# A change to a kernel

A Trainium2 kernel in Tile. Each change is traced through the code before it is run; then its result is given, and at the end why.

## The inputs

From the reference program:

~~~python
kernel_name = 'mk_conv_attn_hybrid_d2_conv_nhwc128_65abf6'
~~~

The reference program's inputs, by name, type and shape:

~~~text
x: float32 [16, 56, 56, 128]
L0_conv_w_qkv: float32 [128, 384]
L0_conv_pos_emb: float32 [13, 13]
L0_conv_w_out: float32 [128, 128]
L0_conv_b_out: float32 [128]
L1_attn_W: float32 [384, 128]
L1_attn_b: float32 [384]
L1_ffn_W: float32 [128, 128]
L1_ffn_V: float32 [128, 128]
L1_ffn_gamma: float32 [128]
L1_ffn_beta: float32 [128]
~~~

## The kernel

This version passes the check below. Parts that the changes do not touch are left out, as marked.

~~~python
import heapq
from contextlib import ExitStack
import concourse.bass as bass
import concourse.tile as tile
from concourse import mybir
from concourse.masks import make_identity
from concourse._compat import with_exitstack
F32 = mybir.dt.float32
AF = mybir.ActivationFunctionType
ALU = mybir.AluOpType
AX = mybir.AxisListType
WS = 7
DISP = 3
NEG = -1e30
HEADS, HD = 4, 32
ROW_PIECES = ((0, 3, 48), (48, 51, 5), (53, 0, 3))
U_ORDER = (7, 0, 1, 2, 3, 4, 5, 6)
KB = 8
WARM = 16
TOL2 = 2.0 ** -38
class Buf:
    def __init__(self, tag):
        self.tag = tag
        self.users = 0
        self.place = None
class Step:
    def __init__(self, engine, cost, rank, emit, after, takes, drops, lag):
        self.engine, self.cost, self.rank, self.emit = engine, cost, rank, emit
        self.takes, self.drops, self.lag = takes, drops, lag
        self.then = []
        self.missing = 0
        for a in after:
            if a is not None:
                a.then.append(self)
                self.missing += 1
class Plan:
    HOP = 0.3
    def __init__(self, bufs):
        self.left = {tag: list(range(n)) for tag, n in bufs.items()}
        self.steps = []
    def step(self, engine, cost, rank, emit, after=(), takes=(), drops=(), lag=None):
        s = Step(engine, cost, rank, emit, after, takes, drops, lag)
        for d in drops:
            d.users += 1
        self.steps.append(s)
        return s
    def emit(self):
        ready = {}
        events = []
        n = 0
        busy = {}
        done = 0
        def push(t, kind, s):
            nonlocal n
            n += 1
            heapq.heappush(events, (t, n, kind, s))
        for s in self.steps:
            ready.setdefault(s.engine, [])
            busy.setdefault(s.engine, False)
            if not s.missing:
                push(0.0, "ready", s)
        order = []
        while events:
            t = events[0][0]
            while events and events[0][0] <= t:
                _, _, kind, s = heapq.heappop(events)
                if kind == "ready":
                    ready[s.engine].append(s)
                elif kind == "idle":
                    busy[s.engine] = False
                else:
                    for d in s.drops:
                        d.users -= 1
                        if not d.users:
                            self.left[d.tag].append(d.place)
                    for a in s.then:
                        a.missing -= 1
                        if not a.missing:
                            ready[a.engine].append(a)
            for e, steps in ready.items():
                if busy[e]:
                    continue
                best = None
                for s in steps:
                    if (best is None or s.rank < best.rank) and all(
                        self.left[d.tag] for d in s.takes
                    ):
                        best = s
                if best is None:
                    continue
                steps.remove(best)
                for d in best.takes:
                    d.place = self.left[d.tag].pop(0)
                busy[e] = True
                order.append(best)
                best.start = t
                done += 1
                push(t + best.cost, "idle", best)
                lag = best.cost if best.lag is None else best.lag
                push(t + lag + self.HOP, "done", best)
        assert done == len(self.steps), (done, len(self.steps))
        self.span = t
        for s in order:
            s.emit()
@with_exitstack
def tile_conv_attn_hybrid(
    ctx: ExitStack,
    tc: tile.TileContext,
    x: bass.AP,
    w_qkv: bass.AP,
    pos_bias: bass.AP,
    w_out: bass.AP,
    b_out: bass.AP,
    attn_wT: bass.AP,
    attn_b: bass.AP,
    ffn_w: bass.AP,
    ffn_wT: bass.AP,
    ffn_vT: bass.AP,
    gamma: bass.AP,
    beta: bass.AP,
    win_mask: bass.AP,
    causal: bass.AP,
    group_avg: bass.AP,
    out: bass.AP,
):
    nc = tc.nc
    B, H, W, C = x.shape
    P = 128
    T = H * W
    CH = 2 * W
    NCH = T // CH
    G = 4
    NG = NCH // G
    NW = W // WS
    WT = WS * WS
    UT = NW * WT
    NU = H // WS
    const = ctx.enter_context(tc.tile_pool(name="const", bufs=1))
    dram = ctx.enter_context(
        tc.tile_pool(name="dram", bufs=1, space=bass.MemoryType.DRAM)
    )
    NJ = CH // KB
    NQ = B // 4
    Q4 = 4 * NCH
    x3_d = dram.tile([B, H, W, C], F32, name="x3_d")
    xs_d = dram.tile([NJ, P, B, KB, NCH], F32, name="xs_d")
    hold = ctx.enter_context(tc.tile_pool(name="hold", bufs=1))
    xt_bufs = [hold.tile([P, NCH, C], F32, name=f"xt_buf{i}") for i in range(3)]
    xw_bufs = [hold.tile([P, NU, NW, 64], F32, name=f"xw_buf{i}") for i in range(2)]
    def load_pieces(b, xt, c0, c1, engines):
        part = x[b].rearrange("(c r) w ch -> r w c ch", r=2)
        i = 0
        for r in range(2):
            for j, col, n in ROW_PIECES:
                engines[i % len(engines)].dma_start(
                    xt[W * r + j : W * r + j + n, c0:c1], part[r, col : col + n, c0:c1]
                )
                i += 1
    def load_xs(to, m, first, last):
        nc.sync.dma_start(
            to.rearrange("p n c -> p (n c)").rearrange("p (b f) -> p b f", b=B)[
                :, first:last
            ],
            xs_d[m, :, first:last].rearrange("p b k n -> p b (k n)"),
        )
    def load_x3(to, m, first, last):
        nc.sync.dma_start(
            to.rearrange("p u w k -> p (u w k)").rearrange("p (g f) -> p g f", g=NQ)[
                :Q4, first:last
            ],
            x3_d.rearrange("b h w c -> (b h w c)").rearrange(
                "(g q f) -> q g f", g=NQ, q=Q4
            )[:, first:last, KB * C * m : KB * C * (m + 1)],
        )
    FIRST = ((0, G), (G, 2 * G), (2 * G, 4 * G), (4 * G, NCH))
    for c0, c1 in FIRST:
        load_pieces(0, xt_bufs[0], c0, c1, (nc.sync, nc.scalar))
    ident = const.tile([P, P], F32, name="ident")
    make_identity(nc, ident)
    wqkv_sb = const.tile([P, 3 * P], F32, name="wqkv_sb")
    nc.sync.dma_start(wqkv_sb, w_qkv)
    gavg_sb = const.tile([P, P], F32, name="gavg_sb")
    nc.scalar.dma_start(gavg_sb, group_avg)
    wout_sb = const.tile([P, P], F32, name="wout_sb")
    nc.scalar.dma_start(wout_sb, w_out)
    bout_sb = const.tile([CH, C], F32, name="bout_sb")
    nc.scalar.dma_start(bout_sb, b_out.partition_broadcast(CH))
    awT_sb = const.tile([P, 3 * P], F32, name="awT_sb")
    nc.scalar.dma_start(awT_sb, attn_wT)
    bv_sb = const.tile([CH, C], F32, name="bv_sb")
    nc.scalar.dma_start(bv_sb, attn_b[2 * C : 3 * C].partition_broadcast(CH))
    fwT_sb = const.tile([P, P], F32, name="fwT_sb")
    nc.scalar.dma_start(fwT_sb, ffn_wT)
    fvT_sb = const.tile([P, P], F32, name="fvT_sb")
    nc.scalar.dma_start(fvT_sb, ffn_vT)
    gamma_sb = const.tile([P, 1], F32, name="gamma_sb")
    nc.scalar.dma_start(gamma_sb, gamma.unsqueeze(1))
    beta_sb = const.tile([P, 1], F32, name="beta_sb")
    nc.scalar.dma_start(beta_sb, beta.unsqueeze(1))
    causal_sb = const.tile([CH, CH], F32, name="causal_sb")
    nc.scalar.dma_start(causal_sb, causal)
    mhalf = const.tile([P, 1], F32, name="mhalf")
    nc.gpsimd.memset(mhalf, -0.5)
    bqk_sb = const.tile([P, 2], F32, name="bqk_sb")
    nc.scalar.dma_start(bqk_sb, attn_b[0 : 2 * C].rearrange("(i p) -> p i", p=P))
    bqk_neg = const.tile([P, 2], F32, name="bqk_neg")
    nc.vector.tensor_scalar(bqk_neg, bqk_sb, -1.0, None, ALU.mult)
    bqk_one = const.tile([P, 2], F32, name="bqk_one")
    nc.vector.tensor_scalar(bqk_one, bqk_sb, 1.0, None, ALU.add)
    mean_sb = const.tile([P, P], F32, name="mean_sb")
    nc.gpsimd.memset(mean_sb, 1.0 / C)
    awc_sb = const.tile([P, 3 * P], F32, name="awc_sb")
    fwTc_sb = const.tile([P, P], F32, name="fwTc_sb")
    with tc.tile_pool(name="ps_c", bufs=2, space=bass.MemoryType.PSUM) as ps_c:
        for w, to, n in ((awT_sb, awc_sb, 3 * P), (fwT_sb, fwTc_sb, P)):
            pc = ps_c.tile([P, n], F32, tag="c", name=f"pcm_{n}")
            nc.tensor.matmul(pc, mean_sb, w, start=True, stop=True)
            nc.vector.tensor_tensor(to, w, pc, ALU.subtract)
            nc.vector.tensor_scalar(to, to, float(C) ** 0.5, None, ALU.mult)
    wmask_sb = const.tile([P, 2, NW, WT], F32, name="wmask_sb")
    nc.sync.dma_start(wmask_sb, win_mask)
    pb_sb = const.tile([P, WT], F32, name="pb_sb")
    nc.gpsimd.memset(pb_sb, 0.0)
    nc.sync.dma_start(pb_sb[0:WT, :], pos_bias)
    nc.sync.dma_start(pb_sb[64 : 64 + WT, :], pos_bias)
    nc.vector.tensor_tensor(
        wmask_sb.rearrange("p a w k -> p (a w) k"),
        wmask_sb.rearrange("p a w k -> p (a w) k"),
        pb_sb.unsqueeze(1).to_broadcast([P, 2 * NW, WT]),
        ALU.add,
    )
    bst = const.tile([P, B * NG, 6], F32, name="bst")
    with ExitStack() as s1:
        keep = s1.enter_context(tc.tile_pool(name="keep", bufs=1))
        big = s1.enter_context(tc.tile_pool(name="big", bufs=1))
        work = s1.enter_context(tc.tile_pool(name="work", bufs=2))
        small = s1.enter_context(tc.tile_pool(name="small", bufs=4))
        psum = bass.MemoryType.PSUM
        ps_a = s1.enter_context(tc.tile_pool(name="ps_a", bufs=1, space=psum))
        ps_b = s1.enter_context(tc.tile_pool(name="ps_b", bufs=3, space=psum))
        ps_st = s1.enter_context(tc.tile_pool(name="ps_st", bufs=1, space=psum))
        BK = 512
        NQ2 = 64 + WT
        pairs = []
        for i in range(2):
            pair = ps_a.tile([P, 2, BK], F32, name=f"pair{i}")
            nc.vector.memset(pair, 0.0)
            pairs.append(pair)
        p_bufs = []
        for i in range(2):
            pb = keep.tile([P, 2, NW, 64], F32, name=f"p_buf{i}")
            nc.gpsimd.memset(pb, 0.0)
            p_bufs.append(pb)
        q_bufs = []
        for i in range(2):
            qb = keep.tile([P, UT], F32, name=f"q_buf{i}")
            q_bufs.append(qb)
        v_bufs = []
        for i in range(2):
            vb = keep.tile([CH, G, C + 1], F32, name=f"v_buf{i}")
            nc.gpsimd.memset(vb, 1.0)
            v_bufs.append(vb)
        for xb in xw_bufs:
            nc.gpsimd.memset(xb, 0.0)
        plan = Plan(
            {
                "a": 2,
                "b": 3,
                "xt": 3,
                "oT": 2,
                "xw": 2,
                "xsT": 2,
                "kT": 2,
                "v": 2,
                "s": 2,
                "pT": 1,
                "xn": 2,
                "xnT": 2,
                "xfT": 1,
                "r": 2,
                "f0": 2,
                "f1": 2,
                "k": 2,
                "A": 2,
            }
        )
        SLOT = 13.0
        def load(b, rank):
            t = {}
            buf = Buf("xt")
            def emit():
                t["xt"] = xt_bufs[buf.place][:CH]
                if b:
                    load_pieces(b, t["xt"], 0, NCH, (nc.sync,))
            s = plan.step("SP", 1.0, rank, emit, takes=[buf], lag=30.0 if b else 2.0)
            if b:
                return t, buf, [s] * NG
            parts = []
            for (c0, c1), lag in zip(FIRST, (4.0, 6.0, 9.0, 12.0), strict=True):
                p = plan.step("SP", 0.1, rank, lambda: None, [s], lag=lag)
                parts += [p] * ((c1 - c0) // G)
            return t, buf, parts
        def transpose_group(pt, xg):
            for cc in range(G):
                nc.tensor.transpose(pt[:, cc, :], xg[:, cc, :], ident[:CH, :CH])
        def turned(b, t, loaded, xw_buf, rank):
            o = {}
            turns, copies = [], []
            R = 2 * G
            stats = []
            o["st"] = None
            for g in range(NG):
                bt = Buf("b")
                rk = rank + SLOT * 6.0 * g / NG
                def turn(g=g):
                    o[g] = ps_b.tile([P, G, CH], F32, tag="b", name=f"ptx_{b}_{g}")
                    transpose_group(o[g], t["xt"][:, G * g : G * (g + 1), :])
                def copy(g=g):
                    xw = o["xw"] = xw_bufs[xw_buf.place]
                    rows = o[g].rearrange("p c (r w j) -> p (c r) w j", r=2, w=NW)
                    y = R * g
                    while y < R * (g + 1):
                        u, i = divmod((y - DISP) % H, WS)
                        n = min(WS - i, R * (g + 1) - y)
                        dst = xw[:, u, :, 0:WT].rearrange("p w (i j) -> p i w j", i=WS)
                        nc.scalar.copy(
                            dst[:, i : i + n], rows[:, y - R * g : y - R * g + n]
                        )
                        y += n
                def stat(g=g):
                    if o["st"] is None:
                        o["st"] = small.tile(
                            [P, NG, 6], F32, tag="gst", name=f"gst_{b}", bufs=2
                        )
                    nc.vector.bn_stats(
                        o["st"][:, g, :], o[g].rearrange("p c t -> p (c t)")
                    )
                pe = plan.step(
                    "PE",
                    0.4,
                    rk,
                    turn,
                    [loaded[g]],
                    takes=[bt] if g else [bt, xw_buf],
                )
                cp = plan.step("ACT", 0.75, rk, copy, [pe], drops=[bt])
                stats.append(plan.step("DVE", 0.63, rk, stat, [pe], drops=[bt]))
                turns.append(pe)
                copies.append(cp)
            rk = rank + SLOT * 6.0
            bg, bv, bb = Buf("b"), Buf("b"), Buf("b")
            def mean():
                o["mv"] = small.tile([P, 2], F32, tag="mv", name=f"mv_{b}", bufs=2)
                nc.vector.bn_aggr(o["mv"], o["st"].rearrange("p g s -> p (g s)"))
            def group_mean():
                o["pg"] = ps_b.tile([P, 1], F32, tag="b", name=f"pgm_{b}")
                nc.tensor.matmul(o["pg"], gavg_sb, o["mv"][:, 0:1], start=True, stop=True)
            def spread():
                o["gm"] = small.tile([P, 1], F32, tag="gm", name=f"gm_{b}", bufs=2)
                nc.vector.tensor_copy(o["gm"], o["pg"])
                d = small.tile([P, 1], F32, tag="gd", name=f"gd_{b}", bufs=2)
                nc.vector.tensor_scalar(d, o["pg"], o["mv"][:, 0:1], None, ALU.subtract)
                o["q"] = small.tile([P, 1], F32, tag="gq", name=f"gq_{b}", bufs=2)
                nc.vector.tensor_scalar(
                    o["q"], d, d, o["mv"][:, 1:2], ALU.mult, ALU.add
                )
            def group_var():
                o["pv"] = ps_b.tile([P, 1], F32, tag="b", name=f"pgv_{b}")
                nc.tensor.matmul(o["pv"], gavg_sb, o["q"], start=True, stop=True)
            def eps():
                o["ve"] = small.tile([P, 1], F32, tag="gve", name=f"gve_{b}", bufs=2)
                nc.vector.tensor_scalar(o["ve"], o["pv"], 1e-5, None, ALU.add)
            def root():
                o["rs"] = small.tile([P, 1], F32, tag="grs", name=f"grs_{b}", bufs=2)
                nc.gpsimd.tensor_tensor(o["rs"], o["ve"], mhalf, ALU.pow)
            def weights():
                o["ws"] = work.tile([P, 3 * P], F32, tag="ws", name=f"ws_{b}")
                nc.scalar.activation(o["ws"], wqkv_sb, AF.Copy, scale=o["rs"])
            def shift():
                o["pb"] = ps_b.tile([P, 3], F32, tag="b", name=f"pgb_{b}")
                for i in range(3):
                    nc.tensor.matmul(
                        o["pb"][:, i : i + 1],
                        o["ws"][:, i * P : (i + 1) * P],
                        o["gm"],
                        start=True,
                        stop=True,
                    )
            def biases():
                bias = small.tile([P, 3], F32, tag="gbias", name=f"gbias_{b}", bufs=2)
                o["bias"] = bias
                nc.vector.tensor_scalar(
                    bias[:, 0:1], o["pb"][:, 0:1], -(HD**-0.5), None, ALU.mult
                )
                nc.vector.tensor_scalar(
                    bias[:, 1:3], o["pb"][:, 1:3], -1.0, None, ALU.mult
                )
            s = plan.step("DVE", 0.4, rk, mean, stats)
            s = plan.step("PE", 0.1, rk, group_mean, [s], takes=[bg])
            s = plan.step("DVE", 0.7, rk, spread, [s], drops=[bg])
            s = plan.step("PE", 0.1, rk, group_var, [s], takes=[bv])
            s = plan.step("DVE", 0.2, rk, eps, [s], drops=[bv])
            s = plan.step("POOL", 0.6, rk, root, [s])
            ws = plan.step("ACT", 0.62, rk, weights, [s])
            s = plan.step("PE", 0.4, rk, shift, [ws], takes=[bb])
            s = plan.step("DVE", 0.35, rk, biases, [s], drops=[bb])
            return o, turns, [*copies, ws, s]
        def row_parts(u):
            y0 = WS * u + DISP
            if y0 + WS <= H:
                return ((0, y0, WS),)
            return ((0, y0, H - y0), (H - y0, 0, WS - (H - y0)))
        last_turn = [None, None]
        last_score = [None, None]
        def window_row(b, u, i, o, t, normed, xw_buf, oT_buf, rank):
# ... lines 416 to 423 left out
            def proj(j, key):
                xk = o["xw"][:, u, :, 0:WT]
                d[key] = ps_b.tile([P, NW, WT], F32, tag="b", name=f"{key}_{n}")
                nc.tensor.matmul(
                    d[key], o["ws"][:, j * P : (j + 1) * P], xk, start=True, stop=True
                )
            def q_out():
                nc.scalar.activation(
                    qT,
                    d["pq"].rearrange("p w k -> p (w k)"),
                    AF.Identity,
                    bias=o["bias"][:, 0:1],
                    scale=HD**-0.5,
                )
            def k_out():
                d["kT"] = work.tile([P, UT], F32, tag="kT", name=f"kT_{n}")
                nc.scalar.activation(
                    d["kT"],
                    d["pk"].rearrange("p w k -> p (w k)"),
                    AF.Identity,
                    bias=o["bias"][:, 1:2],
                )
            def values():
                d["pv"] = ps_b.tile([P, NW // 2, P], F32, tag="b", name=f"pv_{n}")
                for w2 in range(NW // 2):
                    nc.tensor.matmul(
                        d["pv"][:, w2, :],
                        o["xw"][:, u, 2 * w2 : 2 * w2 + 2, :].rearrange(
                            "p w k -> p (w k)"
                        ),
                        o["ws"][:, 2 * P : 3 * P],
                        start=True,
                        stop=True,
                    )
            def v_out():
                d["v"] = work.tile([P, NW // 2, P], F32, tag="v", name=f"v_{n}")
                nc.scalar.copy(d["v"], d["pv"])
            def scores():
                sc = pairs[asc.place]
                d["sc"] = sc
                for w in range(NW):
                    for hh in range(2):
                        for hp in range(2):
                            r = HD * (2 * hp + hh)
                            nc.tensor.matmul(
                                sc[64 * hh : 64 * hh + WT, hp, w * WT : (w + 1) * WT],
                                qT[r : r + HD, w * WT : (w + 1) * WT],
# ... lines 471 to 474 left out
            def masked():
                d["s"] = work.tile([P, 2, NW, WT], F32, tag="s", name=f"s_{n}")
                mask = wmask_sb[:, 1 if u == NU - 1 else 0]
                nc.vector.tensor_tensor(
                    d["s"].rearrange("p h w k -> p h (w k)"),
                    d["sc"][:, :, 0:UT],
                    mask.rearrange("p w k -> p (w k)")
                    .unsqueeze(1)
                    .to_broadcast([P, 2, UT]),
                    ALU.add,
                )
                d["sf"] = d["s"].rearrange("p h w k -> p (h w) k")
            def maxima():
                d["mx"] = small.tile([P, nb], F32, tag="mx", name=f"mx_{n}")
                nc.vector.tensor_reduce(d["mx"], d["sf"], AX.X, ALU.max)
            def minus():
                nc.gpsimd.tensor_tensor(
                    d["sf"],
                    d["sf"],
                    d["mx"].unsqueeze(2).to_broadcast([P, nb, WT]),
                    ALU.subtract,
                )
            prf = pr.rearrange("p h w k -> p (h w) k")[:, :, 0:WT]
            def expo():
                nc.scalar.activation(prf, d["sf"], AF.Exp)
            def sums():
                d["sm"] = small.tile([P, nb], F32, tag="sm", name=f"sm_{n}")
                nc.vector.tensor_reduce(d["sm"], prf, AX.X, ALU.add)
                d["rc"] = small.tile([P, nb], F32, tag="rc", name=f"rc_{n}")
                nc.vector.reciprocal(d["rc"], d["sm"])
            def scaled():
                nc.gpsimd.tensor_tensor(
                    prf, prf, d["rc"].unsqueeze(2).to_broadcast([P, nb, WT]), ALU.mult
                )
            def turn():
                pt = pairs[apt.place].rearrange("p h (w q) -> p h w q", w=NW // 2)
                d["pt"] = pt
                for hp in range(2):
                    for w2 in range(NW // 2):
                        nc.tensor.transpose(
                            pt[:, hp, w2, 0:NQ2],
                            pr[0:NQ2, hp, 2 * w2 : 2 * w2 + 2, :].rearrange(
                                "p w k -> p (w k)"
                            ),
                            ident[0:NQ2, 0:NQ2],
                        )
            def turn_out():
                d["pT"] = work.tile([P, 2, NW // 2, P], F32, tag="pT", name=f"pT_{n}", bufs=1)
                nc.scalar.copy(d["pT"][..., 0:NQ2], d["pt"][..., 0:NQ2])
            def mix():
                pa = pairs[apa.place]
                d["pa"] = pa
                for w2 in range(NW // 2):
                    for h in range(HEADS):
                        for par in range(2):
                            a = 64 * par
                            nc.tensor.matmul(
                                pa[HD * h : HD * (h + 1), par, w2 * WT : (w2 + 1) * WT],
                                d["v"][a : a + WT, w2, HD * h : HD * (h + 1)],
# ... lines 534 to 539 left out
            def mix_out():
                if "oT" not in t:
                    t["oT"] = big.tile([P, H, W], F32, tag="oT", name=f"oT_{b}", bufs=2)
                rows = t["oT"].rearrange("p y (w q j) -> p q w y j", w=NW // 2, q=2)
                for par in range(2):
                    src = d["pa"][:, par, 0 : UT // 2].rearrange(
                        "p (w i j) -> p w i j", w=NW // 2, i=WS
                    )
                    for i0, y0, m in row_parts(u):
                        nc.scalar.activation(
                            rows[:, par, :, y0 : y0 + m],
                            src[:, :, i0 : i0 + m],
                            AF.Identity,
                            bias=o["bias"][:, 2:3],
                        )
            st = plan.step
            pq = st("PE", 0.7, rank, lambda: proj(0, "pq"), [*normed, last_score[i % 2]], takes=[bq])
            q = st("ACT", 0.6, rank, q_out, [pq], drops=[bq])
# ... lines 558 to 577 left out
        def layer_scale(t, g, d, key, rank, after):
            n = f"{key}{t['b']}_{g}"
            def stats():
                st6 = small.tile([CH, G, 6], F32, tag="lst", name=f"lst_{n}")
                d["st"] = st6
                for cc in range(G):
                    nc.vector.bn_stats(st6[:, cc, :], t["xt"][:, G * g + cc, :])
            def join():
                s6 = d["st"].rearrange("p c s -> p s c")
                dm = small.tile([CH, G], F32, tag="ld", name=f"ld_{n}")
                v = small.tile([CH, G], F32, tag="lv", name=f"lv_{n}")
# ... lines 589 to 593 left out
                d["rs"] = small.tile([CH, G], F32, tag="lrs", name=f"lrs_{n}")
# ... lines 595 to 597 left out
            def scale():
                d["xn"] = work.tile([CH, G, C], F32, tag="xn", name=f"xn_{n}")
                nc.gpsimd.tensor_tensor(
                    d["xn"],
                    t["xt"][:, G * g : G * (g + 1), :],
                    d["rs"].unsqueeze(2).to_broadcast([CH, G, C]),
                    ALU.mult,
                )
            def turn():
                d["pt"] = ps_b.tile([P, G, CH], F32, tag="b", name=f"pt_{n}")
                transpose_group(d["pt"], d["xn"])
            xn, bt = Buf("xn"), Buf("b")
            s = plan.step("DVE", 1.14, rank, stats, after)
            s = plan.step("POOL", 2.2, rank, join, [s])
            sc = plan.step("POOL", 1.04, rank, scale, [s], takes=[xn])
            s = plan.step("PE", 0.4, rank, turn, [sc], takes=[bt], drops=[xn])
            return s, bt, sc
        def token_group(b, g, i, t, turned_x, rows_done, oT_buf, rank):
            n = f"{b}_{g}"
            d, df = {}, {}
            st = plan.step
            v1 = v_bufs[i % 2]
            sl = slice(G * g, G * (g + 1))
            def plus_bias():
                nc.gpsimd.tensor_tensor(
                    t["xt"][:, sl, :],
                    t["xt"][:, sl, :],
                    bout_sb.unsqueeze(1).to_broadcast([CH, G, C]),
                    ALU.add,
                )
            def project():
                d["po"] = ps_b.tile([CH, G, C], F32, tag="b", name=f"po_{n}")
                oTf = t["oT"].rearrange("p y w -> p (y w)")
                for cc in range(G):
                    c = G * g + cc
                    nc.tensor.matmul(
                        d["po"][:, cc, :],
                        oTf[:, c * CH : (c + 1) * CH],
                        wout_sb,
                        start=True,
                        stop=True,
                    )
            def plus_attention():
                nc.vector.tensor_tensor(
                    t["xt"][:, sl, :], d["po"], t["xt"][:, sl, :], ALU.add
                )
# ... lines 644 to 656 left out
            def x_out():
                d["xnT"] = work.tile([P, G, CH], F32, tag="xnT", name=f"xnT_{n}")
                nc.scalar.copy(d["xnT"], d["pt"])
            xnT = Buf("xnT")
            xo = st("ACT", 0.55, rank, x_out, [s], takes=[xnT], drops=[bt])
            def feature(j):
                key = f"f{j}"
                bp, r, f = Buf("b"), Buf("r"), Buf(key)
                def proj():
                    d[f"p{j}"] = ps_b.tile([P, G * CH], F32, tag="b", name=f"pqk{j}_{n}")
                    nc.tensor.matmul(
                        d[f"p{j}"],
                        awc_sb[:, j * P : (j + 1) * P],
                        d["xnT"].rearrange("p c t -> p (c t)"),
                        start=True,
                        stop=True,
                    )
                def relu():
                    d[f"r{j}"] = work.tile([P, G * CH], F32, tag="r", name=f"r{j}_{n}")
                    nc.scalar.activation(
                        d[f"r{j}"],
                        d[f"p{j}"],
                        AF.Relu,
                        bias=bqk_neg[:, j : j + 1],
                        scale=-1.0,
                    )
                def expo():
                    nc.scalar.activation(d[f"r{j}"], d[f"r{j}"], AF.Exp, scale=-1.0)
                def larger():
                    d[key] = work.tile([P, G, CH], F32, tag=key, name=f"{key}_{n}")
                    nc.vector.scalar_tensor_tensor(
                        d[key].rearrange("p c t -> p (c t)"),
                        d[f"p{j}"],
                        bqk_one[:, j : j + 1],
                        d[f"r{j}"],
                        ALU.add,
                        ALU.max,
                    )
# ... lines 695 to 700 left out
            def values():
                d["pv"] = ps_b.tile([CH, G, C], F32, tag="b", name=f"plv_{n}")
                for cc in range(G):
                    nc.tensor.matmul(
                        d["pv"][:, cc, :],
                        d["xnT"][:, cc, :],
                        awc_sb[:, 2 * P : 3 * P],
                        start=True,
                        stop=True,
                    )
            def v_out():
                nc.vector.tensor_tensor(
                    v1[:, :, 0:C],
                    d["pv"],
                    bv_sb.unsqueeze(1).to_broadcast([CH, G, C]),
                    ALU.add,
                )
# ... lines 718 to 720 left out
            def turn_k():
                d["pk"] = ps_b.tile([CH, G, C], F32, tag="b", name=f"ptk_{n}")
                for cc in range(G):
                    nc.tensor.transpose(d["pk"][:, cc, :], d["f1"][:, cc, :], ident)
            def k_out():
                d["k"] = work.tile([CH, G, C], F32, tag="k", name=f"k_{n}")
                nc.scalar.copy(d["k"], d["pk"])
# ... lines 728 to 730 left out
            def products():
                d["pA"] = ps_b.tile([CH, G, CH], F32, tag="b", name=f"pA_{n}")
                for cc in range(G):
                    nc.tensor.matmul(
                        d["pA"][:, cc, :],
                        d["f1"][:, cc, :],
                        d["f0"][:, cc, :],
                        start=True,
                        stop=True,
                    )
            def A_out():
                d["A"] = work.tile([CH, G, CH], F32, tag="A", name=f"A_{n}")
                nc.vector.tensor_tensor(
                    d["A"],
                    d["pA"],
                    causal_sb.unsqueeze(1).to_broadcast([CH, G, CH]),
                    ALU.mult,
                )
# ... lines 749 to 751 left out
            def attend(cc):
                c = G * g + cc
                if cc == 0:
                    d["pn"] = pairs[apn.place][:CH]
                to = d["pn"][:, cc // 2, (C + 1) * (cc % 2) : (C + 1) * (cc % 2 + 1)]
                if c > 0:
                    nc.tensor.matmul(
                        to, d["f0"][:, cc, :], t["state"], start=True, stop=False
                    )
                nc.tensor.matmul(
                    to, d["A"][:, cc, :], v1[:, cc, :], start=c == 0, stop=True
                )
            def gather(cc):
                c = G * g + cc
                if c == 0:
                    t["pd"] = ps_st.tile([P, C + 1], F32, tag="st", name=f"pd_{b}")
                nc.tensor.matmul(
                    t["pd"],
                    d["k"][:, cc, :],
                    v1[:, cc, :],
                    start=c == 0,
                    stop=True,
                    skip_group_check=True,
                )
            def copy_state(cc):
                t["state"] = work.tile(
                    [P, C + 1], F32, tag="state", name=f"state_{b}_{G * g + cc}", bufs=2
                )
                nc.scalar.copy(t["state"], t["pd"])
            pns = []
            s = None
            for cc in range(G):
                takes = [apn] if cc == 0 else []
                drops = [bfq, A]
                pn = st(
                    "PE",
                    0.45,
                    rank,
                    lambda cc=cc: attend(cc),
                    [Ao, vo, chain["state"], s],
                    takes=takes,
                    drops=drops,
                )
                s = pn
                pns.append(pn)
                if G * g + cc == NCH - 1:
                    chain["state"] = None
                    continue
                gt = st(
                    "PE",
                    0.22,
                    rank,
                    lambda cc=cc: gather(cc),
                    [ko, vo, chain["kept"], pn],
                    drops=[k],
                )
                s = gt
                chain["state"] = chain["kept"] = st(
                    "ACT", 0.27, rank, lambda cc=cc: copy_state(cc), [gt]
                )
            last_pd[i % 2] = s
            def divisors():
                pn4 = d["pn"][:, :, 0 : 2 * (C + 1)].rearrange(
                    "p a (i c) -> p a i c", i=2
                )
                d["pn4"] = pn4
                den = small.tile([CH, 2, 2], F32, tag="den", name=f"den_{n}")
                nc.vector.tensor_scalar(den, pn4[:, :, :, C], 1e-6, None, ALU.add)
                d["rd"] = small.tile([CH, 2, 2], F32, tag="rd", name=f"rd_{n}")
                nc.vector.reciprocal(d["rd"], den)
            def update():
                for cc in range(G):
                    c = G * g + cc
                    nc.vector.scalar_tensor_tensor(
                        t["xt"][:, c, :],
                        d["pn4"][:, cc // 2, cc % 2, 0:C],
                        d["rd"][:, cc // 2, cc % 2 : cc % 2 + 1],
                        t["xt"][:, c, :],
                        ALU.mult,
                        ALU.add,
                    )
            s = st("DVE", 0.36, rank, divisors, pns)
            up = st("DVE", 1.4, rank, update, [s, scaled], drops=[apn])
            s, bt, scaled = layer_scale(t, g, df, "f", rank, [up])
            def xf_out():
                d["xfT"] = work.tile([P, G, CH], F32, tag="xfT", name=f"xfT_{n}", bufs=1)
                nc.scalar.copy(d["xfT"], df["pt"])
            def whole():
                d["pw"] = ps_b.tile([P, G, CH], F32, tag="b", name=f"pw_{n}")
                nc.tensor.matmul(d["pw"], fwTc_sb, d["xfT"], start=True, stop=True)
            def batch_stats():
                nc.vector.bn_stats(
                    bst[:, b * NG + g, :], d["pw"].rearrange("p c t -> p (c t)")
                )
            def xs_out():
                if "xsT" not in t:
                    t["xsT"] = big.tile([P, CH, NCH], F32, tag="xsT", name=f"xsT_{b}", bufs=2)
                nc.scalar.copy(
                    t["xsT"][:, :, sl], d["pw"].rearrange("p c j -> p j c")
                )
            bw, xfT = Buf("b"), Buf("xfT")
            takes = [t["xs_buf"]] if g == 0 else []
            s = st("ACT", 0.55, rank, xf_out, [s], takes=[xfT], drops=[bt])
            s = st("PE", 0.78, rank, whole, [s], takes=[bw], drops=[xfT])
            xs = st(
                "ACT", 0.55, rank, xs_out, [s], takes=takes, drops=[bw, t["xs_buf"]]
            )
            st("DVE", 0.63, rank, batch_stats, [s], drops=[bw])
            return up, xs, scaled
        def store(b, t, xt_buf, done, rank):
            def emit():
                part = x3_d[b].rearrange("(c r) w ch -> r w c ch", r=2)
                for r in range(2):
                    for j, col, n in ROW_PIECES:
                        nc.sync.dma_start(
                            part[r, col : col + n], t["xt"][W * r + j : W * r + j + n]
                        )
            return plan.step("SP", 1.0, rank, emit, done, drops=[xt_buf], lag=20.0)
        def store_inputs(b, t, done, rank):
            def emit():
                for r in range(2):
                    for m in range(W // KB):
                        t0 = KB * m - DISP
                        cuts = (
                            ((0, W + t0, -t0), (-t0, 0, KB + t0))
                            if t0 < 0
                            else ((0, t0, KB),)
                        )
                        for k0, p0, n in cuts:
                            nc.sync.dma_start(
                                xs_d[r * (W // KB) + m, :, b, k0 : k0 + n, :],
                                t["xsT"][:, W * r + p0 : W * r + p0 + n, :],
                            )
            return plan.step(
                "SP", 1.0, rank, emit, done, drops=[t["xs_buf"]], lag=20.0
            )
        stored = []
        for b in range(B):
            base = SLOT * NU * b
            t, xt_buf, loaded = load(b, base - 2 * SLOT * NU)
            t["b"] = b
            t["xs_buf"] = Buf("xsT")
            oT_buf, xw_buf = Buf("oT"), Buf("xw")
            o, turns, normed = turned(b, t, loaded, xw_buf, base - SLOT * 7.0)
            rows = {}
            for s, u in enumerate(U_ORDER):
                rows[u] = window_row(
                    b, u, b * NU + s, o, t, normed, xw_buf, oT_buf, base + SLOT * s
                )
            ups, xss, scs = [], [], []
            for g in range(NG):
                need = {(y - DISP) % H // WS for y in range(2 * G * g, 2 * G * (g + 1))}
                up, xs, sc = token_group(
                    b,
                    g,
                    b * NG + g,
                    t,
                    turns[g],
                    [rows[u] for u in need],
                    oT_buf,
                    base + SLOT * (2.6 + NU * g / NG),
                )
                ups.append(up)
                xss.append(xs)
                scs.append(sc)
            end = base + SLOT * (NU + 4)
            s3 = store(b, t, xt_buf, [*ups, *scs], end)
            stored.append((s3, store_inputs(b, t, xss, end)))
        ahead = {"xs": {}, "x3": {}}
        def fetch(kind, m, buf, first, last, after, takes=()):
            def emit():
                if kind == "xs":
                    ahead[kind][m] = xt_bufs[buf.place]
                    load_xs(ahead[kind][m], m, first, last)
                else:
                    ahead[kind][m] = xw_bufs[buf.place]
                    load_x3(ahead[kind][m], m, first, last)
            return plan.step("SP", 1.0, end, emit, after, takes=takes, lag=20.0)
        def x3_until(b):
            return [s for s, _ in stored[:b]]
        def xs_until(b):
            return [s for _, s in stored[:b]]
        f12, f13, f3a, f3b = Buf("xt"), Buf("xt"), Buf("xw"), Buf("xw")
        M1, M2 = NJ - 2, NJ - 1
        a = fetch("xs", M1, f12, 0, B - 2, xs_until(B - 2), [f12])
        a3 = fetch("x3", 0, f3a, 0, NQ - 1, [a, *x3_until(B - 4)], [f3a])
        a = fetch("xs", M1, f12, B - 2, B - 1, [a, *xs_until(B - 1)])
        a = fetch("xs", M2, f13, 0, B - 1, [a], [f13])
        b3 = fetch("x3", 1, f3b, 0, NQ - 1, [a3, *x3_until(B - 4)], [f3b])
        a = fetch("xs", M1, f12, B - 1, B, [a, b3, *xs_until(B)])
        a = fetch("xs", M2, f13, B - 1, B, [a])
        with tc.manual_schedule():
            plan.emit()
        early = const.tile([P, 1], F32, name="early")
        nc.scalar.activation(early, mhalf, AF.Sigmoid)
        bmv = const.tile([P, 2], F32, name="bmv")
        nc.vector.bn_aggr(bmv, bst.rearrange("p g s -> p (g s)"))
        bsc = const.tile([P, 1], F32, name="bsc")
        nc.vector.tensor_scalar(bsc, bmv[:, 1:2], 1e-5, None, ALU.add)
        nc.gpsimd.tensor_tensor(bsc, bsc, mhalf, ALU.pow)
        nc.vector.tensor_tensor(bsc, bsc, gamma_sb, ALU.mult)
        bsh = const.tile([P, 1], F32, name="bsh")
        nc.vector.tensor_tensor(bsh, bmv[:, 0:1], bsc, ALU.mult)
        nc.vector.tensor_tensor(bsh, beta_sb, bsh, ALU.subtract)
    SEG = NCH
    GB = B // 2
    out_q = (
        out.rearrange("b h w c -> (b h w c)")
        .rearrange("(g q j c) -> q g j c", g=NQ, q=Q4, j=CH)
    )
    with ExitStack() as s2:
        rin = s2.enter_context(tc.tile_pool(name="rin", bufs=1))
        ryo = s2.enter_context(tc.tile_pool(name="ryo", bufs=2))
        rst = s2.enter_context(tc.tile_pool(name="rst", bufs=1))
        psum = bass.MemoryType.PSUM
        ps_s = s2.enter_context(tc.tile_pool(name="ps_s", bufs=1, space=psum))
        ps_o = s2.enter_context(tc.tile_pool(name="ps_o", bufs=2, space=psum))
        y0 = rst.tile([P, B, SEG], F32, name="y0")
        yend = rst.tile([P, B, SEG], F32, name="yend")
        nc.gpsimd.memset(y0, 0.0)
        z_bufs = []
        for i in range(6):
            zb = ps_s.tile([P, 2, GB, SEG], F32, name=f"z_buf{i}")
            nc.tensor.matmul(
                zb.rearrange("p k b s -> p (k b s)"),
                ident,
# ... lines 978 to 983 left out
        xs_ring = [rin.tile([P, NCH, C], F32, name=f"xs_ring{i}") for i in range(2)]
# ... lines 985 to 988 left out
        x3_ring.append(rin.tile([P, NU, NW, 64], F32, name="x3_ring"))
        def xs_of(m):
            to = ahead["xs"].get(m, xs_ring[m % 3])
            return to.rearrange("p n c -> p (n c)").rearrange(
                "p (b k n) -> p b k n", b=B, k=KB
            )
        def x3_of(m):
            return (
                x3_ring[m % 3]
                .rearrange("p u w k -> p (u w k)")
                .rearrange("p (g k c) -> p g k c", g=NQ, k=KB)[:Q4]
            )
        def inputs(pair):
            m, k, ns, slot, _ = pair
            for g in range(2):
                nc.vector.tensor_scalar(
                    z_bufs[3 * g + slot][:, :, :, 0:ns],
                    xs_of(m)[:, GB * g : GB * (g + 1), k : k + 2, 0:ns].rearrange(
                        "p b k s -> p k b s"
                    ),
                    bsc,
                    None,
                    ALU.mult,
                )
        def step(z, y_prev, y):
            if y_prev is not None:
                nc.tensor.matmul(
                    z, fvT_sb, y_prev, start=False, stop=True, skip_group_check=True
                )
            nc.scalar.activation(y, z, AF.Sigmoid, bias=bsh)
        def segments(n, prev):
            warm = prev is None
            pairs = []
            if warm:
                prev = [None, None]
                for j in range(CH - WARM, CH, 2):
                    pairs.append((j // KB, j % KB, SEG - 1, len(pairs) % 3, True))
            for j in range(0, CH, 2):
                pairs.append((j // KB, j % KB, SEG, len(pairs) % 3, False))
            def load_inputs(m):
                if m not in ahead["xs"]:
                    load_xs(xs_ring[m % 3], m, 0, B)
            def load_layer(m):
                first = NQ - 1 if n == "a" and m in ahead["x3"] else 0
                load_x3(x3_ring[m % 3], m, first, NQ)
            blocks = {}
            def turned_half(at, h):
                m, k = at
                y, _ = blocks[m]
                if h == 0:
                    blocks["po"] = ps_o.tile([Q4, NQ, C], F32, tag="o", name=f"pot_{n}{m}_{k}")
                for q in range(NQ // 2 * h, NQ // 2 * (h + 1)):
                    nc.tensor.transpose(
                        blocks["po"][:, q, :],
                        y[:, k, 4 * q : 4 * (q + 1), :].rearrange("p b s -> p (b s)"),
                        ident,
                    )
            def plus_layer(at):
                m, k = at
                y, o = blocks[m]
                nc.vector.tensor_tensor(
                    o[:, :, k, :], blocks["po"], x3_of(m)[:, :, k, :], ALU.add
                )
                if k == KB - 1:
                    nc.sync.dma_start(out_q[:, :, KB * m : KB * (m + 1), :], o)
                    if m + 3 < NJ:
                        load_layer(m + 3)
# ... lines 1056 to 1059 left out
            inputs(pairs[1])
            last = None
            for p, (m, k0, ns, slot, warming) in enumerate(pairs):
                if not warming and k0 == 0:
                    y = ryo.tile([P, KB, B, SEG], F32, tag="y", name=f"y_{n}_{m}")
                    o = ryo.tile([Q4, NQ, KB, C], F32, tag="o", name=f"o_{n}_{m}")
                    blocks[m] = y, o
                for i in range(2):
                    k = k0 + i
                    for g in range(2):
                        gb = slice(GB * g, GB * (g + 1))
                        if not warming:
                            to = blocks[m][0][:, k, gb, :]
                        elif KB * m + k == CH - 1:
                            to = y0[:, gb, 1:SEG]
                        else:
                            yw = ryo.tile(
# ... lines 1077 to 1079 left out
                        z = z_bufs[3 * g + slot][:, i, :, 0:ns]
                        if not warming and KB * m + k == 0:
                            prev[g] = y0[:, gb, :]
                        step(z, prev[g], to)
                        prev[g] = to
                        if last is not None:
                            turned_half(last, g)
                    if last is not None:
                        plus_layer(last)
                    if not warming:
                        last = m, k
                    if i == 0 and p + 2 < len(pairs):
                        inputs(pairs[p + 2])
                        m2, k2, _, _, warming2 = pairs[p + 2]
                        if not warming2 and k2 == KB - 2 and m2 + 3 < NJ:
                            load_inputs(m2 + 3)
            nc.vector.tensor_copy(yend, blocks[NJ - 1][0][:, KB - 1])
            turned_half(last, 0)
            turned_half(last, 1)
            plus_layer(last)
        with tc.manual_schedule():
            segments("a", None)
        d = rst.tile([P, B, SEG - 1], F32, name="seam")
# ... lines 1103 to 1107 left out
        cnt = rst.tile([P, 1], F32, name="seam_count")
        nc.vector.tensor_reduce(cnt, d, AX.XY, ALU.add)
        ones = rst.tile([P, 1], F32, name="ones")
        nc.vector.memset(ones, 1.0)
        pc = ps_o.tile([1, 1], F32, tag="o", name="pc")
        nc.tensor.matmul(pc, cnt, ones, start=True, stop=True)
        bad = rst.tile([1, 1], mybir.dt.int32, name="bad")
        nc.vector.tensor_scalar(
# ... lines 1116 to 1123 left out
def _constants():
# ... lines 1125 to 1139 left out
    causal = (time[:, None] <= time[None, :]).astype(np.float32)
    ch = np.arange(128) // 4
    avg = (ch[:, None] == ch[None, :]).astype(np.float32) * np.float32(0.25)
    return {"win_mask": mask, "causal": causal, "group_avg": avg}
def _arrays(inputs):
# ... lines 1145 to 1164 left out
def _program(arrays):
    import concourse.bacc as bacc
    nc = bacc.Bacc("TRN2", target_bir_lowering=False, num_devices=1)
    args = [
        nc.dram_tensor(n, a.shape, mybir.dt.from_np(a.dtype), kind="ExternalInput").ap()
        for n, a in arrays.items()
    ]
    shape = arrays["in_x_dram"].shape
    args.append(nc.dram_tensor("out_0_dram", shape, F32, kind="ExternalOutput").ap())
    with tile.TileContext(nc) as tc:
        tile_conv_attn_hybrid(tc, *args)
    return nc
def kernel(**inputs):
    from concourse.bass_utils import run_bass_kernel_spmd as run
    arrays = _arrays(inputs)
    r = run(_program(arrays), [arrays], core_ids=[0])
    return r.results[0]["out_0_dram"]
~~~

## The check

Each version is built for the chip and then run in the instruction-level simulator with its race detector on. The run must end, and the outputs must be finite and agree with the reference within bounds. A version can fail by a data race, a semaphore race, a deadlock, NaN or inf, wrong values, a read of memory that it has not written, or a refusal by the build. The simulator fills memory that was never written with NaN and refuses most reads of bytes that still belong to an earlier tile. Tile gives a tile its slot at its first write; tiles of one tag take their slots in the order in which the code first writes them, while other ready work may be reordered; a deadlock over slots is found when the kernel is built.

## Change 1, to the kernel above

~~~diff
--- before.py
+++ after.py
@@ -142,7 +142,8 @@
     NJ = CH // KB
     NQ = B // 4
     Q4 = 4 * NCH
-    x3_d = dram.tile([B, H, W, C], F32, name="x3_d")
+    PADQ = P - Q4
+    x3_d = dram.tile([B * T + PADQ * CH, C], F32, name="x3_d")
     xs_d = dram.tile([NJ, P, B, KB, NCH], F32, name="xs_d")
     hold = ctx.enter_context(tc.tile_pool(name="hold", bufs=1))
     xt_bufs = [hold.tile([P, NCH, C], F32, name=f"xt_buf{i}") for i in range(3)]
@@ -164,13 +165,16 @@
             xs_d[m, :, first:last].rearrange("p b k n -> p b (k n)"),
         )
     def load_x3(to, m, first, last):
+        src = x3_d.rearrange("(q j) c -> q (j c)", j=CH)[
+            :, KB * C * m : KB * C * (m + 1)
+        ]
+        at = src[Q4 * first : Q4 * (last - 1) + P]
+        step = [[at.ap[0][0], P], [Q4 * at.ap[0][0], last - first], at.ap[1]]
         nc.sync.dma_start(
             to.rearrange("p u w k -> p (u w k)").rearrange("p (g f) -> p g f", g=NQ)[
-                :Q4, first:last
+                :, first:last
             ],
-            x3_d.rearrange("b h w c -> (b h w c)").rearrange(
-                "(g q f) -> q g f", g=NQ, q=Q4
-            )[:, first:last, KB * C * m : KB * C * (m + 1)],
+            bass.AP(tensor=at.tensor, offset=at.offset, ap=step),
         )
     FIRST = ((0, G), (G, 2 * G), (2 * G, 4 * G), (4 * G, NCH))
     for c0, c1 in FIRST:
@@ -262,6 +266,10 @@
             v_bufs.append(vb)
         for xb in xw_bufs:
             nc.gpsimd.memset(xb, 0.0)
+        nc.scalar.dma_start(
+            x3_d[B * T :].rearrange("(p j) c -> p (j c)", p=P),
+            xw_bufs[1].rearrange("p u w k -> p (u w k)")[:, 0 : PADQ * CH * C // P],
+        )
         plan = Plan(
             {
                 "a": 2,
@@ -860,7 +868,9 @@
             return up, xs, scaled
         def store(b, t, xt_buf, done, rank):
             def emit():
-                part = x3_d[b].rearrange("(c r) w ch -> r w c ch", r=2)
+                part = x3_d[T * b : T * (b + 1)].rearrange(
+                    "(c r w) ch -> r w c ch", r=2, w=W
+                )
                 for r in range(2):
                     for j, col, n in ROW_PIECES:
                         nc.sync.dma_start(
~~~

### Trace

1. Hunks in order.
 - Hunk 1: `x3_d` changes from [B, H, W, C] to a 2-D DRAM tile [B*T + PADQ*CH, C].
 - Hunk 2: `load_x3` writes all 128 partitions of `to`, from a hand-built source AP with three dims.
 - Hunk 3: one new DMA on the scalar queue, from `xw_bufs[1]` to the tail of `x3_d`.
 - Hunk 4: `store` addresses `x3_d` by token rows.
 - No PSUM bank, hand-written semaphore or pool tag changes.

2. Sizes. `KB` is 8, `WS` 7, and `ROW_PIECES` covers 56 columns, so W = 56, CH = 112. `load_xs` views NCH*C = B*KB*NCH, so B = C/KB = 16 with C = 128. Square images give T = 3136, NCH = 28, NU = NW = 8, NQ = 4, Q4 = 112, NJ = 14. A check: the x3 buffer holds 8*8*64 = 4096 floats per partition, which is NQ*KB*C = 4*1024. PADQ = 16, and `x3_d` has 50176 + 1792 = 51968 rows.

3. The source view. `"(q j) c -> q (j c)"` with j = 112 gives 51968/112 = 464 rows of 14336 elements. The column cut for m = 0 is 0:1024, for m = 7 it is 7168:8192, and for m = 13 it is 13312:14336, the exact end of a row. With first = 0, last = 4, `at` is rows 0:464. With first 3, last 4 it is 336:464. With first 0, last 3 it is 0:352. All stay inside 464.

4. Does the hand-built pattern give the old element to each used partition? `step` is [[14336, 128], [112*14336, n], [1, 1024]]. Partition q, group g reads row 112*(first+g) + q. The old view `"(g q f) -> q g f"` with q = 112 read flat row 112*g + q, the same for q < 112. The largest row touched is 112*(last-1) + 127, the last row of the slice. No access leaves the tensor.

5. The destination. `to` as [128, 4, 1024], sliced `[:, first:last]`, has shape [128, n, 1024], equal to the source. Dim 0 alone steps partitions, and later dims stay in the 4096-element row, so the Trainium skill's DMA rule about SBUF patterns ("DMA: Bandwidth & Descriptors") is kept. The overlap of rows between groups is on the source side; that page allows a source to repeat and restricts only the destination. There are at most 512 runs of 4 KiB, far from the descriptor limit.

6. What is read into partitions 112..127? For g the rows are 112(g+1) .. 112(g+1)+15. For g = 0 that is batch 4's start (28 rows per batch), for g = 1 batch 8, for g = 2 batch 12 (rows 336..351), for g = 3 the pad rows 448..463. The question is whether each is written before each read.

7. Pad rows. `x3_d[B * T :]` is 1792 x 128; `"(p j) c -> p (j c)"` with p = 128 gives [128, 1792]. The source is the first 16*112*128/128 = 1792 of 4096 columns of `xw_bufs[1]`, whose bytes come from `nc.gpsimd.memset(xb, 0.0)` just above. Shapes match and dtype is F32. Both ends are tiles, so Tile orders memset, DMA and the later ACT writes of `xw_bufs[1]`, and also the later reads of the pad. The DMA is traced before the plan and long before any `load_layer`.

8. Batch 12 rows in the early fetches. `fetch("x3", 0, f3a, 0, NQ - 1, [a, *x3_until(B - 4)], ...)` names only stores 0..11, while the read now reaches batch 12. If the fetch were emitted before store(12), Tile would see no write to wait for and the bytes would be unwritten. This needs the other predecessor.

9. `a` is `fetch("xs", M1, f12, 0, B - 2, xs_until(B - 2), ...)`, which needs `store_inputs` of batches 0..13 done, so also of batch 12. In `token_group` the second `layer_scale` gives `scaled`, then turn, `xf_out`, `whole`, `xs_out`; each xs step therefore follows its `up` and its `sc`. `store(12)` waits on `[*ups, *scs]`, so it is ready strictly before `store_inputs(12)`, which waits on `xss`. Both have engine SP and rank `end`; neither takes a buffer. The picker uses `s.rank < best.rank`, so on a tie the earlier entry of the ready list wins. `store(12)` starts and is emitted before `store_inputs(12)`, hence before `a` and before `a3`. `b3` follows `a3`.

10. Emission order alone is not completion. Issue on one SP queue does not order a DMA read behind a DMA write, as the same skill page warns. Here the RAW dependency on `x3_d` is tracked by Tile: `bass.AP(tensor=at.tensor, ...)` keeps the tile's own tensor, and its offsets span the rows of batch 12. The wait is for an earlier instruction, so no cycle arises on SP. Stores 13..15 write rows 364..447, outside 0..351, so no later write touches what the early fetch reads.

11. Batches 4 and 8 are in `x3_until(12)`. Full loads and the first = 3 loads come in `segments`, after `plan.emit()`, so all stores are traced before them.

12. `store`. `x3_d[T*b : T*(b+1)]` with `"(c r w) ch -> r w c ch"`, r = 2, w = 56 puts (c, r, w) at token 112c + 56r + w. The old form had h = 2c + r, token 56h + w: the same. For b = 0 rows 0:3136, b = 7 rows 21952:25088, b = 15 rows 47040:50176, which ends where the pad begins. `part[r, col : col + n]` is [n, 28, 128], matching `t["xt"]` slices, and the six pieces cover every row.

13. Wider destination and its reuse. In `xw_bufs` the fetches now also write partitions 112..127, which window code read earlier; f3a and f3b take the Buf after its drop, and Tile tracks the same tile. Groups 0..2 and group 3 are disjoint columns. `x3_of` still ends in `[:Q4]`, so the extra partitions are never consumed. Ring reload at `load_layer(m + 3)` follows the printed read in `plus_layer`. The ring lines and the first loads of `segments` are partly left out; the diff does not touch them.

14. Space: no SBUF or PSUM tile grows; DRAM grows by 1792*512 bytes. The new DMA is on an HWDGE queue without a cast, which is legal.

15. Forecast. The riskiest access is the early x3 fetch reading batch 12's first 16 rows without naming store(12). It is closed by `xs_until(B - 2)` through `a`, the ready order of the two stores, and Tile's RAW wait. A residual doubt is how dependency tracking treats the overlapping hand-built AP. A clean run is expected.

Verdict before the run: it passes the check (chance of passing: 86 in 100).

### Result

The version passed the check.

## Why change 1 passed

A near version produced NaN or inf:

~~~text
NonfiniteError: x3_d_60 has 16384 nan elements, 12.5%
~~~

From that version to this one:

~~~diff
--- before.py
+++ after.py
@@ -267,4 +267,8 @@
         for xb in xw_bufs:
             nc.gpsimd.memset(xb, 0.0)
+        nc.scalar.dma_start(
+            x3_d[B * T :].rearrange("(p j) c -> p (j c)", p=P),
+            xw_bufs[1].rearrange("p u w k -> p (u w k)")[:, 0 : PADQ * CH * C // P],
+        )
         plan = Plan(
             {
~~~

The easiest place to break was group 3 of the widened `load_x3`. With Q4 = 112 and PADQ = 16, partitions 112..127 of that group read rows 448..463 of the `"(q j) c -> q (j c)"` view. `store` covers only B*T = 50176 token rows, that is view rows 0..447. The only writer of the rest is `nc.scalar.dma_start(x3_d[B * T :]...)`, fed from zeroed `xw_bufs[1]` and traced before the plan.

The near version lacks exactly that DMA. Its message fits: one group's read has 128 * 1024 = 131072 elements, and 16 * 1024 = 16384 of them are 12.5%. A four-group read would hold 524288 elements, of which 16384 is 3.1%. So the read is likely `load_layer` with `first = NQ - 1`, taken for m = 0 or 1. The early fetches stop at `NQ - 1` and never reach the pad.

The rule is the check's: memory never written holds NaN, and the message reports it in the read. `x3_of` cuts to `[:Q4]`, so the pad never enters the output; in the near version a chip would likely only load unused bytes (not run).

The second risk, batch 12's rows 336..351 read early, is held by `xs_until(B - 2)` through `a`.

The trace in hindsight. The forecast was right. Steps 6 and 7 decided it: they name view rows 448..463 and the one DMA that writes them, which the near version's message confirms. Steps 8 to 10 close the other real risk, the unnamed `store(12)`: `a` needs `store_inputs(12)`, which becomes ready after `store(12)`, and stores 13..15 start at row 364, above 351. Step 13 leans partly on left-out ring lines. The clean run shows no fault from the overlapping hand-built AP, for this simulator run only.

To carry over. When a DMA read is widened to all 128 partitions over a padded DRAM tile, work out which rows the extra partitions reach in each group and find the writer of each before the first read, even if the extra partitions are never consumed.
